# A change to a kernel

A Trainium2 kernel in raw Bass. Each change is traced through the code before it is run; then its result is given, and at the end why.

## The inputs

From the reference program:

~~~python
kernel_name = 'mk_adj_resnorm_d2_adj_r2_3a7ebd'
_drawn_inputs = setup_inputs
def setup_inputs(seed: int=0):
    np.random.seed(seed)
    _w = jnp.asarray
    def _rec_inputs():
        import jax
        import jax.numpy as jnp
        _gk = jax.random.key(seed)
        x = 7.22e-05 + 1 * jax.random.normal(jax.random.fold_in(_gk, 1), (16, 512, 128), jnp.float32)
        _a = jax.random.bernoulli(jax.random.fold_in(_gk, 2), 0.03125, (512, 512))
        _a = jnp.logical_or(_a, jnp.swapaxes(_a, -1, -2))
        _a = jnp.logical_or(_a, jnp.eye(512, dtype=bool))
        _af = _a.astype(jnp.float32)
        _af = _af * jax.random.uniform(jax.random.fold_in(_gk, 3), (512, 512), jnp.float32, 0.05, 0.000976562)
        adj = _af
        return (x, adj)
    x, adj = _rec_inputs()
    def _L0_gnn_setup():
        import jax, jax.numpy as jnp
        import numpy as np
        N_STEPS = 8
        SPATIAL_SCALE = 1.0
        key = jax.random.key(seed)
        ks = jax.random.split(key, 6)
        B, N, D = (32, 512, 128)
        x = jax.random.normal(ks[0], (B, N, D), dtype=jnp.float32)
        adj_mx = jax.random.uniform(ks[1], (N, N), dtype=jnp.float32) / N
        alpha_train = jnp.ones((N,), dtype=jnp.float32)
        w = jnp.eye(D, dtype=jnp.float32) + 0.01 * jax.random.normal(ks[2], (D, D), dtype=jnp.float32)
        d = jax.random.uniform(ks[3], (D,), dtype=jnp.float32)
        fc_in_w = jax.random.normal(ks[4], (D, D), dtype=jnp.float32) * (1.0 / np.sqrt(D))
        fc_in_b = jnp.zeros((D,), dtype=jnp.float32)
        return {'x': x, 'adj_mx': adj_mx, 'alpha_train': alpha_train, 'w': w, 'd': d, 'fc_in_w': fc_in_w, 'fc_in_b': fc_in_b, 'vt': 0}
    _L0_gnn_all = _L0_gnn_setup()
    _L0_gnn_in = {k: v for k, v in _L0_gnn_all.items() if k in ('alpha_train', 'w', 'd', 'fc_in_w', 'fc_in_b')}
    del _L0_gnn_all
    def _L1_gnn_setup():
        import jax, jax.numpy as jnp
        import numpy as np
        B, N, IN_DIM, OUT_DIM, H = (2, 2048, 128, 128, 4)
        HEAD_DIM = OUT_DIM // H
        EDGE_P = 0.01
        key = jax.random.key(seed)
        k1, k2, k3 = jax.random.split(key, 3)
        h = jax.random.normal(k1, (B, N, IN_DIM), dtype=jnp.float32)
        W = jax.random.normal(k2, (IN_DIM, 3 * OUT_DIM), dtype=jnp.float32) / np.sqrt(IN_DIM)
        adj = (jax.random.uniform(k3, (N, N)) < EDGE_P).astype(jnp.float32)
        adj = jnp.maximum(adj, jnp.eye(N, dtype=jnp.float32))
        return {'h': h, 'W': W, 'adj': adj}
    _L1_gnn_all = _L1_gnn_setup()
    _L1_gnn_in = {k: v for k, v in _L1_gnn_all.items() if k in ('W',)}
    del _L1_gnn_all
    return {'x': x, 'adj': adj, 'L0_gnn_alpha_train': _L0_gnn_in['alpha_train'], 'L0_gnn_w': _L0_gnn_in['w'], 'L0_gnn_d': _L0_gnn_in['d'], 'L0_gnn_fc_in_w': _L0_gnn_in['fc_in_w'], 'L0_gnn_fc_in_b': _L0_gnn_in['fc_in_b'], 'L1_gnn_W': _L1_gnn_in['W']}
def setup_inputs(seed=0):
    import zlib
    import numpy as np
    out = dict(_drawn_inputs(seed))
    spreads = {'L0_gnn_alpha_train': (1.0, 0.2), 'L0_gnn_fc_in_b': (0.0, 0.1)}
    factors = {}
    for name, (base, spread) in spreads.items():
        noise = np.random.default_rng([zlib.crc32(name.encode()), seed]).standard_normal(out[name].shape)
        drawn = base * np.exp(spread * noise) if base else spread * noise
        out[name] = jnp.asarray(drawn.astype(out[name].dtype))
    for name, factor in factors.items():
        out[name] = (out[name] * factor).astype(out[name].dtype)
    return out
~~~

## The kernel

This version passes the check below. Parts that the changes do not touch are left out, as marked.

~~~python
from contextlib import ExitStack
import concourse.bass as bass
from concourse import mybir
F32 = mybir.dt.float32
F32R = mybir.dt.float32r
ALU = mybir.AluOpType
ACT = mybir.ActivationFunctionType
B, N, D = 16, 512, 128
P = 128
NT = N // P
IPG = 2
NG = B // IPG
STEPS = 8
DT = 1.0 / STEPS
H = 4
HD = D // H
# ... lines 17 to 19 left out
SLOT = D + 2
RS = STEPS + 1
PW = 3
BLK = RS // PW
QUAD = 32
KS = 3 * HD
KT = KS + 2
TH = 2
L0_UNITS = (("Z", 1), ("XT", 0), ("Z", 2), ("C", 2), ("YT", 0), ("J", 0), ("YT", 1), ("J", 1))
L0_BANK = (0, 1, 0, 1, 1, 0, 0, 1)
L0_SPLIT = (("Z", 1), ("XT", 0), ("Z", 2), ("YT", 0), ("YT", 1))
UPB = len(L0_UNITS)
HPB = len(L0_SPLIT)
EPB = (L0_BANK.count(0), L0_BANK.count(1))
PE_EVENTS = [
# ... lines 35 to 37 left out
    ("S", 3, 2, 2), ("S", 3, 3, 2), ("K", 2, 0, 1), ("TR", 1, 0, 2), ("TR", 1, 1, 2), ("C", 2, 0, 0),
    ("TR", 1, 2, 2), ("TR", 1, 3, 2), ("C", 1, 0, 0), ("YT", 0, 0, 0), ("TR", 2, 0, 2), ("TR", 2, 1, 2),
    ("V", 3, 0, 1), ("S", 0, 0, 1), ("S", 0, 1, 1), ("J", 0, 0, 0), ("S", 0, 2, 1), ("TR", 2, 2, 2),
    ("S", 0, 3, 1), ("TR", 2, 3, 2), ("C", 0, 0, 0), ("S", 1, 0, 1), ("S", 1, 1, 1), ("YT", 1, 0, 0),
    ("TR", 3, 0, 2), ("TR", 3, 1, 2), ("S", 1, 2, 1), ("S", 1, 3, 1), ("TR", 3, 2, 2), ("J", 1, 0, 0),
    ("TR", 3, 3, 2), ("S", 2, 0, 1), ("S", 2, 1, 1), ("MT", 0, 0, 1), ("PV", 0, 0, 2),
]
ACT_EVENTS = [
    ("TR", 3, 3, 3), ("S", 2, 1, 2), ("OT", 0, 0, 3), ("S", 2, 2, 2), ("S", 2, 3, 2), ("Z", 1, 0, 0),
    ("X1T", 0, 0, 1), ("TR", 0, 0, 2), ("Q", 1, 0, 1), ("XT", 0, 0, 0), ("S", 3, 0, 2), ("TR", 0, 1, 2),
    ("Z", 2, 0, 0), ("S", 3, 1, 2), ("TR", 0, 2, 2), ("K", 2, 0, 1), ("TR", 0, 3, 2), ("C", 2, 0, 0),
    ("TR", 1, 0, 2), ("TR", 1, 1, 2), ("XS", 0, 0, 0), ("YT", 0, 0, 0), ("S", 3, 2, 2), ("TR", 1, 2, 2),
# ... lines 50 to 56 stand in the diff
    ("S", 2, 3, 2), ("TR", 3, 2, 3), ("LN1B", 0, 0, 1), ("TR", 3, 3, 3), ("TR", 0, 0, 2), ("TR", 0, 1, 2),
    ("Z", 1, 0, 0), ("S", 3, 0, 2), ("CB", 0, 0, 3), ("TR", 0, 2, 2), ("TR", 0, 3, 2), ("S", 3, 1, 2),
    ("QL", 1, 0, 1), ("XT", 0, 0, 0), ("Z", 2, 0, 0), ("S", 3, 2, 2), ("TR", 1, 0, 2), ("TR", 1, 1, 2),
# ... lines 60 to 66 stand in the diff
]
SP_EVENTS = [
    ("STK", 0, 0, 2), ("STK", 1, 0, 2), ("OUT", 0, 0, 4), ("STK", 2, 0, 2), ("STK", 3, 0, 2), ("XIN", 0, 0, 0),
    ("MT", 0, 0, 2),
]
PE_DRAIN = [
# ... lines 73 to 79 left out
    ("MT", 0, 0, 15), ("PV", 1, 0, 14), ("S", 2, 2, 15), ("S", 2, 3, 15), ("PV", 2, 0, 14), ("S", 3, 0, 15),
# ... lines 81 to 86 left out
ACT_DRAIN = [
# ... lines 88 to 92 left out
    ("S", 1, 0, 15), ("TR", 3, 1, 14), ("S", 1, 1, 15), ("S", 1, 2, 15), ("S", 1, 3, 15), ("MT", 0, 0, 15),
# ... lines 94 to 124 left out
def schedule(table, drain, g, j):
    if isinstance(g, int) and g == NG:
        for kind, n, i, b in drain:
            yield kind, n, i, b, b % IPG
    else:
        for kind, n, i, lag in table:
            b = g * IPG + j - lag
            if not isinstance(g, int) or b >= 0:
                yield kind, n, i, b, (j - lag) % IPG
def after_first(b):
    return not isinstance(b, int) or b > 0
# ... lines 136 to 147 left out
def gnn_kernel(nc, x, adj, alpha, w, d, fc_w, fc_b, w_qkv, out):
    with ExitStack() as ctx:
        def sb(name, shape, dt=F32):
            return ctx.enter_context(nc.sbuf_tensor(name, shape, dt))
        def sem(name):
            return ctx.enter_context(nc.semaphore(name))
        ident = sb("ident", [P, P])
        mask = sb("mask", [P, NT, N])
        maskT = sb("maskT", [P, NT, N])
        PTh = sb("PTh", [P, PW, NT, N], F32R)
# ... lines 158 to 165 stand in the diff
        alph = sb("alph", [P, NT])
        rate = sb("rate", [P, NT])
        nrate = sb("nrate", [P, NT])
        xin = sb("xin", [P, 2, NT, D])
        z = sb("z", [P, 2, PW, N], F32R)
        zh, zl = z[:, 0], z[:, 1]
        Xh = sb("Xh", [P, NT, D], F32R)
        Xl = sb("Xl", [P, NT, D], F32R)
        Yh = sb("Yh", [P, NT, D], F32R)
        Yl = sb("Yl", [P, NT, D], F32R)
        YT = sb("YT", [P, N])
        x1 = sb("x1", [P, NT, D])
        x1res = sb("x1res", [P, 2, NT, D])
        x1T = sb("x1T", [P, N])
        qh = sb("qh", [P, N], F32R)
        ql = sb("ql", [P, N], F32R)
        kh = sb("kh", [P, N], F32R)
# ... lines 183 to 194 stand in the diff
        Ml = sb("Ml", [TH * NT, P], F32R)
        E = sb("E", [P, 2, NT, N])
        ET = sb("ET", [P, H, NT, N])
        oT = sb("oT", [P, N])
        sums = sb("sums", [P, 2, H * NT])
        rec = sb("rec", [P, H * NT])
        att = sb("att", [P, NT, D])
        y = sb("y", [P, NT, D])
        stats = sb("stats", [P, 2, NT, 6])
        mv = sb("mv", [P, 2, NT, 2])
# ... lines 205 to 210 stand in the diff
        Ph = Qs[:, :, :]
        Pl = bass.AP(z, 0, [list(z[:, 0, 0, :].ap[0]), [N, NT], [1, N]])
        def bank(name):
            return ctx.enter_context(nc.psum_tensor(name, [P, N], F32))
        psL = [bank("psL0"), bank("psL1")]
        psS = [bank("psS0"), bank("psS1")]
        psE = [bank("psE0"), bank("psE1")]
        psO = bank("psO")
        psM = bank("psM")
        R_BANKS = [psL[0], psL[1], psO]
        P_BANKS = psS + psE
# ... lines 222 to 227 left out
        c_pool = sem("c_pool")
# ... lines 229 to 240 left out
        pt_hi = sem("pt_hi")
        pt_lo = sem("pt_lo")
        rt_mm = sem("rt_mm")
        rt_hi = sem("rt_hi")
# ... lines 245 to 252 stand in the diff
        ut_mm = sem("ut_mm")
        l0_ev = [sem("l0_ev0"), sem("l0_ev1")]
        x_high = sem("x_high")
        x_split = sem("x_split")
# ... lines 257 to 261 left out
        stacked = [sem(f"stacked{h}") for h in range(H)]
# ... lines 263 to 286 left out
        def f(ap):
            return ap.bitcast(F32)
# ... lines 289 to 292 left out
        def l0_unit(it, piece):
            return UPB * it + L0_UNITS.index(piece)
# ... lines 295 to 304 left out
        block = ctx.enter_context(nc.Block())
        @block.sync
        def _(sp):
# ... lines 308 to 318 left out
            def stack(dst, parts, h):
                rows = slice(h * HD, (h + 1) * HD)
                for r, part in enumerate(parts):
                    sp.dma_start(f(dst[r * HD:(r + 1) * HD, h, :]),
                                 f(part[rows, :])).then_inc(stacked[h], 16)
            def iteration(g, j):
                for kind, n, i, b, parity in schedule(SP_EVENTS, SP_DRAIN, g, j):
                    if kind == "XIN":
                        if isinstance(b, int) and b == B - 1:
                            continue
                        if after_first(b):
                            sp.wait_ge(l0_mm, l0_unit(b - 1, ("XT", 0)) + 1)
                            sp.wait_ge(x_split, b)
                        sp.dma_start(xin[:, 1 - parity:2 - parity, :, :],
                                     x_v[:, bass.ds(b + 1, 1)]).then_inc(xin_in[1 - parity], 16)
                    elif kind == "STK":
# ... lines 335 to 340 left out
                        stack(Qs, (qh, ql, qh), n)
                        if n == 0:
                            sp.wait_ge(m_ev, MPB * b + 3)
                        stack(Ks, (kh, kh, kl), n)
                    elif kind == "MT":
                        sp.wait_ge(mt_lo, b + 1)
                        for row, part in enumerate((Mh, Ml)):
                            sp.dma_start(f(Qs[KS + row:KS + row + 1, 0:TH, :]), f(part[:, :])).then_inc(mt_in, 16)
                    elif kind == "OUT":
                        sp.wait_ge(y_done, b + 1)
                        sp.dma_start(out_v[:, bass.ds(b, 1)],
# ... lines 352 to 354 left out
        @block.gpsimd
        def _(pool):
            nc.gpsimd.memset(ident[:, :], 0.0).then_inc(c_ident, 1)
            pool.wait_ge(c_ident, 1)
            nc.gpsimd.affine_select(out=ident[:, :], in_=ident[:, :], compare_op=ALU.not_equal, fill=1.0,
                                    base=0, pattern=[[-1, P]], channel_multiplier=1).then_inc(c_ident, 1)
            nc.gpsimd.memset(Rst[:, 1, 1:RS + 1, :], 0.0).then_inc(c_pool, 1)
# ... lines 362 to 376 stand in the diff
                nc.gpsimd.tensor_tensor(Pl[:, t, :], P_sb[:, t, :], f(Ph[:, t, :]),
                                        ALU.subtract).then_inc(p_lo, 1)
            def low_x(b, parity):
# ... lines 380 to 386 stand in the diff
            def inverse_root(which, count):
                pool.wait_ge(ln[which], 3 * count + 3)
                nc.gpsimd.tensor_tensor(rstd[:, which, :], var[:, which, :], minus_half[:, :],
                                        ALU.pow).then_inc(root[which], 1)
            def iteration(g, j):
                for kind, n, i, b, parity in schedule(POOL_EVENTS, POOL_DRAIN, g, j):
# ... lines 393 to 396 left out
                    elif kind == "KEEP":
                        pool.wait_ge(x1_done, b + 1)
                        if not isinstance(b, int) or b > 1:
                            pool.wait_ge(z_done, b - 1)
                        carry_waits(pool, pool_passed)
                        nc.gpsimd.tensor_copy(x1res[:, parity, :, :], x1[:, :, :]).then_inc(x1_kept, 1)
                    elif kind == "XS":
                        if not (isinstance(b, int) and b == B - 1):
                            low_x(b + 1, 1 - parity)
            run_iterations(pool, iteration)
        @block.scalar
        def _(act):
            act.wait_ge(in_alpha, 16)
            nc.scalar.activation(rate[:, :], alph[:, :], ACT.Tanh, scale=0.5).then_inc(c_act, 1)
# ... lines 411 to 429 stand in the diff
                act.wait_ge(rt_mm, c + 1)
# ... lines 431 to 439 stand in the diff
            def exponential(a, parity, h, i):
                s = s_unit(a, h, i)
                act.wait_ge(s_max, s + 1)
                if h >= TH and after_first(a):
                    act.wait_ge(t_mm, s_unit(a - 1, h, NT))
                row = Sm[:, i % 2, :]
                nc.scalar.activation(row if h < TH else E[:, h % 2, i, :], row, ACT.Exp, scale=-1.0,
                                     bias=negmax[:, h * NT + i:h * NT + i + 1],
                                     accum_out=sums[:, parity, h * NT + i:h * NT + i + 1]).then_inc(s_exp, 1)
            def iteration(g, j):
                for kind, n, i, b, parity in schedule(ACT_EVENTS, ACT_DRAIN, g, j):
                    if kind == "XS":
                        if not (isinstance(b, int) and b == B - 1):
                            split_x(1 - parity, g + parity + 1)
                    elif (kind, n) in L0_SPLIT:
                        act.wait_ge(l0_mm, l0_unit(b, (kind, n)) + 1)
                        bank = psL[L0_BANK[L0_UNITS.index((kind, n))]]
                        if kind == "YT":
                            high(bank[:, :].rearrange("p (t d) -> p t d", d=D), Yh[:, :, :]).then_inc(l0_hi, 1)
                        else:
                            high(bank[:, :], zh[:, n, :]).then_inc(l0_hi, 1)
                    elif (kind, n) in L0_UNITS:
                        act.wait_ge(l0_mm, l0_unit(b, (kind, n)) + 1)
                        bank = L0_BANK[L0_UNITS.index((kind, n))]
                        nc.scalar.activation(YT[:, :], psL[bank][:, :], ACT.Copy).then_inc(l0_ev[bank], 1)
                    elif kind == "X1T":
                        act.wait_ge(m_mm, MPB * b + 1)
                        nc.scalar.activation(x1T[:, :], psM[:, :], ACT.Copy).then_inc(m_ev, 1)
                    elif kind in ("Q", "K"):
# ... lines 469 to 473 left out
                        high(psM[:, :], dst[:, :]).then_inc(m_hi, 1)
                    elif kind == "V":
                        act.wait_ge(m_mm, MPB * b + n + 1)
                        nc.scalar.activation(V[:, parity, :, :], psM[:, :].rearrange("p (t d) -> p t d", d=D),
                                             ACT.Copy).then_inc(m_ev, 1)
                    elif kind == "S":
                        exponential(b, parity, n, i)
                    elif kind == "MT":
# ... lines 482 to 484 left out
                        nc.scalar.activation(Mh[:, :], psM[0:TH * NT, 0:P], ACT.Copy, scale=1 / SCALE).then_inc(mt_hi, 1)
                    elif kind == "TR" and n < TH:
                        act.wait_ge(t_ev[i % 2], (b * H + n) * (NT // 2) + i // 2 + 1)
                        nc.scalar.activation(ET[:, n, i, :], ET[:, n, i, :], ACT.Exp, scale=SCALE).then_inc(st_exp, 1)
                    elif kind == "TR" and not by_vector(b, i):
                        act.wait_ge(t_mm, s_unit(b, n, i) + 1)
                        nc.scalar.activation(ET[:, n, i, :], e_bank(b, n, i)[:, :], ACT.Copy).then_inc(t_ev[i % 2], 1)
                    elif kind == "OT":
                        act.wait_ge(o_mm, b + 1)
                        nc.scalar.activation(oT[:, :], psO[:, :], ACT.Copy).then_inc(o_ev, 1)
            run_iterations(act, iteration)
        @block.tensor
        def _(pe):
            mm = nc.tensor.matmul
            def repeated(ap, times):
                return bass.AP(ap.tensor, ap.offset, [list(ap.ap[0]), [0, times], list(ap.ap[-1])])
            pe.wait_ge(c_ident, 2)
            pe.wait_ge(in_w, 32)
            nc.tensor.transpose(psM[:, 0:D], w_sb[:, :], ident[:, :]).then_inc(c_pe, 1)
            pe.wait_ge(c_vec, 3)
            mm(psM[:, 0:D], wdT[:, :], wT[:, :], start=True, stop=True).then_inc(c_pe, 1)
            def recurrence(t):
                pe.wait_ge(rec_ev, t + 1)
                for c in range(t // 3 + 1):
                    k0, k1 = 3 * c, min(3 * c + 3, t + 1)
                    last = mm(R_BANKS[c][:, 0:(k1 - k0) * SLOT], Qm[:, :],
                              Rst[:, t % 2, 1 + k0:1 + k1, :], start=True, stop=True)
                last.then_inc(rec_mm, 1)
            def power(i, m):
                at = slice(m * P, (m + 1) * P)
# ... lines 515 to 517 left out
                pe.wait_ge(pt_lo, NT * (i - 1) + m + 1)
                for left, right, ready, count in ((Ph, PTh, None, 0), (Ph, PTl, pt_lo, NT * i),
                                                  (Pl, PTh, p_lo, NT)):
                    if m == 0 and ready is not None:
                        pe.wait_ge(ready, count)
                    for k in range(NT):
# ... lines 524 to 529 stand in the diff
                    last = nc.tensor.transpose(P_BANKS[m][:, t * P:(t + 1) * P],
                                               P_sb[:, t, m * P:(m + 1) * P], ident[:, :])
                    if t == NT - 1:
                        last.then_inc(pt_mm, 1)
                if t == 1:
                    pe.wait_ge(in_fc, 32)
                    pe.wait_ge(c_pool, 3)
                if t > 0:
                    recurrence(t - 1)
            for m in range(NT):
                power(1, m)
# ... lines 541 to 554 stand in the diff
                for q in range(4 * c, min(4 * c + 4, RS)):
                    last = nc.tensor.transpose(R_BANKS[c][:, (q - 4 * c) * D:(q - 4 * c + 1) * D],
# ... lines 557 to 582 stand in the diff
                return last
            def scores(a, h, i):
                s = s_unit(a, h, i)
                if i == 0:
                    pe.wait_ge(stacked[h], 6 * 16 * (a + 1))
                if isinstance(s, int) and s == 0:
                    pe.wait_ge(c_vec, 5 + NT)
                    pe.wait_ge(ones_in, 1)
                if not isinstance(s, int) or s >= 2:
                    pe.wait_ge(s_max, s - 1)
                mm(psS[i % 2][:, :], Qs[0:KS, h, i * P:(i + 1) * P], Ks[0:KS, h, :],
                   start=True, stop=True).then_inc(s_mm, 1)
            def iteration(g, j):
                for kind, n, i, b, parity in schedule(PE_EVENTS, PE_DRAIN, g, j):
                    if kind in ("X1T", "Q", "K", "V"):
                        pe.wait_ge(m_ev, MPB * b + n)
                    if kind == "XT":
                        pe.wait_ge(xin_in[parity], 16 * (g + 1))
                        if after_first(b):
                            pe.wait_ge(l0_ev[1], l0_free(b, 1, 0))
                        for t in range(NT):
                            last = nc.tensor.transpose(psL[1][:, t * P:(t + 1) * P], xin[:, parity, t, :], ident[:, :])
                        last.then_inc(l0_mm, 1)
                    elif kind == "Z":
                        if n == 1:
                            pe.wait_ge(x_split, b + 1)
                            if after_first(b):
                                pe.wait_ge(l0_ev[0], l0_free(b, 0, 0))
                        else:
                            pe.wait_ge(l0_ev[0], l0_free(b, 0, 1))
# ... lines 613 to 620 stand in the diff
                            pe.wait_ge(l0_ev[1], l0_free(b, 1, 3))
                        coefficients(b, n)
                    elif kind == "J":
                        if n == 0:
                            pe.wait_ge(l0_ev[1], l0_free(b, 1, 3))
                        else:
# ... lines 627 to 633 stand in the diff
                            if after_first(b):
                                pe.wait_ge(mt_lo, b)
                        elif n == 0:
                            pe.wait_ge(l0_ev[1], l0_free(b, 1, 2))
                        else:
                            pe.wait_ge(l0_ev[0], l0_free(b, 0, 3))
                        bank = psM if kind == "UT" else psL[L0_BANK[L0_UNITS.index((kind, n))]]
                        for t in range(NT):
                            nodes = slice(t * P, (t + 1) * P)
                            last = nc.tensor.transpose(bank[:, nodes], YT[:, nodes], ident[:, :])
                        last.then_inc(ut_mm if kind == "UT" else l0_mm, 1)
                    elif kind == "X1T":
                        pe.wait_ge(x1_done, b + 1)
                        for t in range(NT):
                            last = nc.tensor.transpose(psM[:, t * P:(t + 1) * P], x1[:, t, :], ident[:, :])
                        last.then_inc(m_mm, 1)
                    elif kind in ("Q", "K"):
                        cols = slice(0, D) if kind == "Q" else slice(D, 2 * D)
                        mm(psM[:, :], W_sb[:, cols], x1T[:, :], start=True, stop=True).then_inc(m_mm, 1)
                    elif kind == "V":
                        cols = slice(2 * D, 3 * D)
                        for t in range(NT):
                            nodes = slice(t * P, (t + 1) * P)
                            last = mm(psM[:, nodes], x1T[:, nodes], W_sb[:, cols], start=True, stop=True)
                        last.then_inc(m_mm, 1)
                    elif kind == "S":
                        scores(b, n, i)
                    elif kind == "TR":
# ... lines 662 to 670 left out
                        elif late(b, n, i) and i == 2:
                            pe.wait_ge(l0_ev[0], EPB[0] * B)
                        elif late(b, n, i) and i == 3:
                            pe.wait_ge(l0_ev[1], EPB[1] * B)
                        elif after_first(evacuated):
                            pe.wait_ge(t_ev[i % 2], evacuated)
                        if n < TH:
                            last = mm(e_bank(b, n, i)[:, :], Ks[0:KT, n, i * P:(i + 1) * P], Qs[0:KT, n, :],
                                      start=True, stop=True)
                        else:
                            for t in range(NT):
                                last = nc.tensor.transpose(e_bank(b, n, i)[:, t * P:(t + 1) * P],
                                                           E[:, n % 2, t, i * P:(i + 1) * P], ident[:, :])
                        last.then_inc(t_mm, 1)
                    elif kind == "MT":
                        pe.wait_ge(m_ev, MPB * (b + 1))
                        pe.wait_ge(s_max, s_unit(b, TH, 0))
                        nc.tensor.transpose(psM[0:TH * NT, 0:P], negmax[:, 0:TH * NT], ident[:, :]).then_inc(mt_mm, 1)
                    elif kind == "PV":
# ... lines 690 to 693 left out
                        pe.wait_ge(t_ev[n % 2], (b * H + H - 1) * (NT // 2) + n // 2 + 1)
                        for h in range(H):
                            rows = slice(h * HD, (h + 1) * HD)
                            last = mm(psO[rows, :], V[:, parity, n, rows], ET[:, h, n, :],
                                      start=n == 0, stop=n == NT - 1)
                        if n == NT - 1:
                            last.then_inc(o_mm, 1)
                    elif kind == "CB":
                        pe.wait_ge(o_ev, b + 1)
                        for t in range(NT):
# ... lines 704 to 709 stand in the diff
                            last = nc.tensor.transpose(P_BANKS[m][:, t * P:(t + 1) * P],
                                                       adj_sb[:, t, m * P:(m + 1) * P], ident[:, :])
                        last.then_inc(a_mm, 1)
            run_iterations(pe, iteration)
        @block.vector
        def _(dve):
            V_ = nc.vector
            dve.wait_ge(in_w, 32)
            V_.tensor_scalar(dclip[:, :], dcol[:, :], 0.0, 1.0, ALU.max, ALU.min).then_inc(c_vec, 1)
            dve.wait_ge(c_pe, 1)
            dve.wait_ge(c_vec, 1)
            V_.tensor_copy(wT[:, :], psM[:, 0:D]).then_inc(c_vec, 1)
            V_.tensor_scalar(wdT[:, :], psM[:, 0:D], dclip[:, 0:1], None, ALU.mult).then_inc(c_vec, 1)
            dve.wait_ge(c_ident, 2)
            dve.wait_ge(c_pool, 3)
            for par in range(2):
                V_.tensor_scalar(Rst[:, par, 0, 0:D], ident[:, :], DT, None, ALU.mult)
            V_.tensor_scalar(decay_ident[:, :], ident[:, :], 1.0 - DT, None, ALU.mult).then_inc(c_vec, 1)
            dve.wait_ge(c_vec, 4)
            dve.wait_ge(c_pe, 2)
            V_.scalar_tensor_tensor(out=Qm[:, :], in0=psM[:, 0:D], scalar=DT, in1=decay_ident[:, :],
                                    op0=ALU.mult, op1=ALU.add).then_inc(rec_ev, 1)
            dve.wait_ge(c_act, 1)
            V_.tensor_scalar(nrate[:, :], rate[:, :], -DT / 4, -DT / 4, ALU.mult, ALU.add).then_inc(r_done, 1)
            dve.wait_ge(r_done, 1)
            V_.tensor_scalar(rate[:, :], nrate[:, :], -1.0, None, ALU.mult).then_inc(r_done, 1)
            def recurrence(t):
# ... lines 737 to 739 left out
                for c in range(t // 3 + 1):
                    k0, k1 = 3 * c, min(3 * c + 3, t + 1)
                    V_.tensor_tensor(Rst[:, new, 1 + k0:1 + k1, :],
                                     R_BANKS[c][:, 0:(k1 - k0) * SLOT].rearrange("p (k s) -> p k s", s=SLOT),
                                     Rst[:, old, k0:k1, :], ALU.add)
                V_.tensor_copy(Rst[:, new, 2 + t, :], Rst[:, old, 1 + t, :]).then_inc(rec_ev, 1)
            def power_low(i, m):
                dve.wait_ge(pt_hi, i * NT + m + 1)
                V_.tensor_tensor(PTl[:, i, m, :], P_BANKS[m][:, :], f(PTh[:, i, m, :]),
                                 ALU.subtract).then_inc(pt_lo, 1)
            dve.wait_ge(r_done, 2)
            for t in range(NT):
                dve.wait_ge(in_adj[t], 16)
                V_.tensor_scalar(P_sb[:, t, :], adj_sb[:, t, :], rate[:, t:t + 1], None,
                                 ALU.mult).then_inc(r_done, 1)
                dve.wait_ge(r_done, 3 + t)
                diag = P_sb[:, t, t * P:(t + 1) * P]
                V_.scalar_tensor_tensor(out=diag, in0=ident[:, :], scalar=nrate[:, t:t + 1], in1=diag,
                                        op0=ALU.mult, op1=ALU.add).then_inc(p_sb, 1)
# ... lines 759 to 761 left out
                    recurrence(t - 1)
            for m in range(NT):
                power_low(0, m)
            recurrence(2)
# ... lines 766 to 785 stand in the diff
                dve.wait_ge(rt_hi, c + 1)
# ... lines 787 to 795 stand in the diff
            def low(bank_ap, hi, dst):
                return V_.tensor_tensor(dst, bank_ap, f(hi), ALU.subtract)
            def moments(which, count, src):
                s = ln[which]
                for t in range(NT):
                    ins = V_.bn_stats(stats[:, which, t, :], src(t))
                ins.then_inc(s, 1)
                dve.wait_ge(s, 3 * count + 1)
                carry_waits(dve, dve_passed)
                for t in range(NT):
                    ins = V_.bn_aggr(mv[:, which, t, :], stats[:, which, t, :])
                ins.then_inc(s, 1)
                dve.wait_ge(s, 3 * count + 2)
                V_.tensor_scalar(var[:, which, :], mv[:, which, :, 1], EPS, None, ALU.add).then_inc(s, 1)
            def normalise(which, count, src, dst):
                dve.wait_ge(root[which], count + 1)
                for t in range(NT):
                    ins = V_.tensor_scalar(dst(t), src(t), mv[:, which, t, 0:1],
                                           rstd[:, which, t:t + 1], ALU.subtract, ALU.mult)
                return ins
            def maximum(a, h, i):
                s = s_unit(a, h, i)
                at = h * NT + i
                dve.wait_ge(s_mm, s + 1)
                if not isinstance(s, int) or s >= 2:
                    dve.wait_ge(s_exp, s - 1)
                carry_waits(dve, dve_passed)
                V_.tensor_tensor_reduce(out=Sm[:, i % 2, :], in0=psS[i % 2][:, :], in1=mask[:, i, :],
                                        scale=-SCALE, scalar=3e38, op0=ALU.add, op1=ALU.min,
# ... lines 825 to 830 stand in the diff
                        if kind == "YT":
                            low(psL[bank][:, :].rearrange("p (t d) -> p t d", d=D), Yh[:, :, :],
# ... lines 833 to 838 stand in the diff
                    elif kind == "LN1B":
                        dve.wait_ge(x1_kept, b)
                        normalise(0, b, lambda t: psM[:, t * P:(t + 1) * P],
                                  lambda t: x1[:, t, :]).then_inc(x1_done, 1)
                    elif kind in ("QL", "KL"):
                        dve.wait_ge(m_hi, (MPB - 2) * b + n)
                        h_, l_ = {"QL": (qh, ql), "KL": (kh, kl)}[kind]
                        low(psM[:, :], h_[:, :], l_[:, :]).then_inc(m_ev, 1)
                    elif kind == "S":
                        maximum(b, n, i)
                    elif kind == "MT":
                        dve.wait_ge(mt_hi, b + 1)
                        V_.scalar_tensor_tensor(out=Ml[:, :], in0=psM[0:TH * NT, 0:P], scalar=1 / SCALE,
                                                in1=f(Mh[:, :]), op0=ALU.mult, op1=ALU.subtract).then_inc(mt_lo, 1)
                    elif kind == "TR" and n < TH:
                        if n == 0 and i == 0 and after_first(b):
                            dve.wait_ge(o_mm, b)
                        dve.wait_ge(t_mm, s_unit(b, n, i) + 1)
                        V_.tensor_tensor(ET[:, n, i, :], e_bank(b, n, i)[:, :], maskT[:, i, :],
                                         ALU.add).then_inc(t_ev[i % 2], 1)
                    elif kind == "TR" and by_vector(b, i):
                        dve.wait_ge(t_mm, s_unit(b, n, i) + 1)
                        V_.tensor_copy(ET[:, n, i, :], e_bank(b, n, i)[:, :]).then_inc(t_ev[i % 2], 1)
                    elif kind == "CB":
                        V_.reciprocal(rec[:, :], sums[:, parity, :]).then_inc(r_done, 1)
# ... lines 864 to 870 left out
                    elif kind == "LN2A":
                        dve.wait_ge(x1_kept, b + 1)
                        dve.wait_ge(c_ev, b + 1 + C_FREE)
                        V_.tensor_tensor(att[:, :, :], att[:, :, :], x1res[:, parity, :, :], ALU.add).then_inc(z_done, 1)
                        dve.wait_ge(z_done, b + 1)
                        moments(1, b, lambda t: att[:, t, :])
                    elif kind == "LN2B":
                        dve.wait_ge(y_out, 16 * b + Y_FREE)
                        normalise(1, b, lambda t: att[:, t, :], lambda t: y[:, t, :]).then_inc(y_done, 1)
                if isinstance(g, int) and g == 0 and j == 0:
                    V_.tensor_scalar(mask[:, :, :], adj_sb, 0.0, NEG, ALU.is_equal, ALU.mult).then_inc(c_vec, 1)
# ... lines 882 to 903 left out
~~~

## The check

Each version is built for the chip and then run in the instruction-level simulator with its race detector on. The run must end, and the outputs must be finite and agree with the reference within bounds. A version can fail by a data race, a semaphore race, a deadlock, NaN or inf, wrong values, a read of memory that it has not written, or a refusal by the build. The simulator fills memory that was never written with NaN and refuses most reads of bytes that still belong to an earlier tile. The race detector takes semaphore waits and drains, with what follows from them, as order. Queue order serves between TensorE's matmuls and transposes, except in the row-tile case below; on another engine it does not order a compute instruction's write after an earlier compute instruction's read, whatever the distance. It also counts as data races, when nothing orders them, two engines on one PSUM bank and 32-partition quadrant, reads included; two matmuls from different row tiles of one tiling mode into one bank and quadrant; and two Pool instructions in which different Q7 cores both read or both write the same 16 partitions, the cores being counted from each operand's start partition. A wait on an engine's compute instruction covers its earlier compute instructions. Most reads of SBUF or PSUM bytes last written under another tensor's name are refused, padding included.

## Change 1, to the kernel above

~~~diff
--- before.py
+++ after.py
@@ -50,7 +50,7 @@
     ("V", 3, 0, 1), ("TR", 1, 3, 2), ("TR", 2, 0, 2), ("S", 3, 3, 2), ("TR", 2, 1, 2), ("S", 0, 0, 1),
     ("S", 0, 1, 1), ("J", 0, 0, 0), ("TR", 2, 2, 2), ("S", 0, 2, 1), ("TR", 2, 3, 2), ("S", 0, 3, 1),
     ("YT", 1, 0, 0), ("TR", 3, 0, 2), ("S", 1, 0, 1), ("TR", 3, 1, 2), ("S", 1, 1, 1), ("S", 1, 2, 1),
-    ("S", 1, 3, 1), ("J", 1, 0, 0), ("MT", 0, 0, 1), ("TR", 3, 2, 2), ("S", 2, 0, 1),
+    ("S", 1, 3, 1), ("MT", 0, 0, 1), ("TR", 3, 2, 2), ("S", 2, 0, 1),
 ]
 DVE_EVENTS = [
     ("S", 2, 1, 2), ("LN1A", 0, 0, 1), ("TR", 2, 3, 3), ("TR", 3, 0, 3), ("TR", 3, 1, 3), ("S", 2, 2, 2),
@@ -60,7 +60,7 @@
     ("KL", 2, 0, 1), ("LN2A", 0, 0, 3), ("TR", 1, 2, 2), ("TR", 1, 3, 2), ("S", 3, 3, 2), ("YT", 0, 0, 0),
     ("LN2B", 0, 0, 3), ("TR", 2, 0, 2), ("S", 0, 0, 1), ("S", 0, 1, 1), ("S", 0, 2, 1), ("S", 0, 3, 1),
     ("TR", 2, 1, 2), ("S", 1, 0, 1), ("S", 1, 1, 1), ("YT", 1, 0, 0), ("TR", 2, 2, 2), ("S", 1, 2, 1),
-    ("S", 1, 3, 1), ("S", 2, 0, 1), ("MT", 0, 0, 1),
+    ("S", 1, 3, 1), ("J", 1, 0, 0), ("S", 2, 0, 1), ("MT", 0, 0, 1),
 ]
 POOL_EVENTS = [
     ("XS", 0, 0, 0), ("LN1A", 0, 0, 0), ("KEEP", 0, 0, 0), ("LN2A", 0, 0, 2),
@@ -158,8 +158,10 @@
         PTl = sb("PTl", [P, PW, NT, N], F32R)
         Rh = sb("Rh", [P, RS, D], F32R)
         Rl = sb("Rl", [P, RS, D], F32R)
-        rb = sb("rb", [P, BLK, D], F32R)
-        Wst = sb("Wst", [P, N], F32R)
+        biasT = sb("biasT", [P, N])
+        brow = sb("brow", [3 * QUAD + 1, D])
+        fold = sb("fold", [2 * QUAD, PW])
+        rowsum = sb("rowsum", [P, NT])
         W_sb = sb("W_sb", [P, 3 * D])
         dcol = sb("dcol", [P, 1])
         dclip = sb("dclip", [P, 1])
@@ -183,12 +185,10 @@
         kl = sb("kl", [P, N], F32R)
         Qs = sb("Qs", [P, H, N], F32R)
         Ks = sb("Ks", [P, H, N], F32R)
-        sel = Ks[:, 0:PW, 0:P]
-        spread = Ks[:, PW, 0:D]
         V = sb("V", [P, 2, NT, D])
         w_sb, wT, wdT, Qm = (x1res[:, 0, t, :] for t in range(4))
         decay_ident = x1res[:, 1, 3, :]
-        bcols = bass.AP(x1res, NT * D, [list(x1res[:, 0, 0, :].ap[0]), [3 * QUAD, BLK], [1, 3 * QUAD]])
+        bcols = x1res[:, 1, 0, 0:3 * QUAD + 1]
         Sm = sb("Sm", [P, 2, N])
         negmax = sb("negmax", [P, H * NT])
         Mh = sb("Mh", [TH * NT, P], F32R)
@@ -205,6 +205,8 @@
         var = sb("var", [P, 2, NT])
         rstd = sb("rstd", [P, 2, NT])
         minus_half = sb("minus_half", [P, NT])
+        wrow = att[0:3 * QUAD + 1, :, :].rearrange("p t d -> p (t d)")
+        wcols = [t[:, :].rearrange("p (t c) -> p t c", c=P) for t in (kh, qh, ql)]
         Rst = bass.AP(ET, 0, [list(ET[:, 0, 0, :].ap[0]), [(RS + 1) * SLOT, 2], [SLOT, RS + 1], [1, SLOT]])
         P_sb = E[:, 0, :, :]
         adj_sb = E[:, 1, :, :]
@@ -245,8 +247,8 @@
         rt_lo = sem("rt_lo")
         bias_in = sem("bias_in")
         bias_mm = sem("bias_mm")
-        bias_hi = sem("bias_hi")
-        bias_lo = sem("bias_lo")
+        bias_ev = sem("bias_ev")
+        w_sum = sem("w_sum")
         xin_in = [sem("xin_in0"), sem("xin_in1")]
         l0_mm = sem("l0_mm")
         l0_hi = sem("l0_hi")
@@ -362,15 +364,18 @@
             nc.gpsimd.memset(Rst[:, 0, 2:RS + 1, :], 0.0)
             nc.gpsimd.memset(Rst[:, 0, 1, D + 1:SLOT], 0.0).then_inc(c_pool, 1)
             nc.gpsimd.memset(Rst[:, :, 0, :], 0.0).then_inc(c_pool, 1)
-            nc.gpsimd.memset(bcols[:, :, :], 0.0).then_inc(c_pool, 1)
-            nc.gpsimd.memset(f(sel[:, :, :]), 0.0).then_inc(c_pool, 1)
-            nc.gpsimd.memset(f(spread[:, :]), 1.0 / P).then_inc(c_pool, 1)
+            nc.gpsimd.memset(bcols[:, :], 0.0).then_inc(c_pool, 1)
+            for t in (kh, qh, ql):
+                nc.gpsimd.memset(f(t[:, :]), 0.0).then_inc(c_pool, 1)
+            nc.gpsimd.memset(att[:, :, :], 0.0).then_inc(c_pool, 1)
             nc.gpsimd.memset(minus_half[:, :], -0.5).then_inc(c_pow, 1)
             pool.wait_ge(c_pow, 1)
-            pool.wait_ge(c_pool, 6)
-            for i in range(PW):
-                nc.gpsimd.memset(f(sel[:, i, :]).rearrange("p (h r) -> p h r", r=QUAD)[:, 0:3, i:RS:PW],
-                                 1.0).then_inc(c_pool, 1)
+            pool.wait_ge(c_pool, 8)
+            nc.gpsimd.memset(f(wcols[0][:, :, 0:1]), 1.0).then_inc(c_pool, 1)
+            nc.gpsimd.memset(f(wcols[1][:, :, QUAD:QUAD + 1]), 1.0).then_inc(c_pool, 1)
+            pool.wait_ge(c_pool, 10)
+            nc.gpsimd.memset(wrow[3 * QUAD:3 * QUAD + 1, :], 1.0).then_inc(c_pool, 1)
+            pool.wait_ge(c_pool, 11)
             pool.wait_ge(p_sb, NT)
             for t in range(NT):
                 pool.wait_ge(p_hi, t + 1)
@@ -380,7 +385,6 @@
                 pool.wait_ge(x_high, b + 1)
                 nc.gpsimd.tensor_tensor(Xl[:, :, :], xin[:, parity], f(Xh[:, :, :]), ALU.subtract).then_inc(x_split, 1)
             low_x(0, 0)
-            pool.wait_ge(bias_mm, 1)
             pool.wait_ge(x_split, 1)
             nc.gpsimd.memset(f(Ks[KS:KT, :, :]), 1.0).then_inc(ones_in, 1)
             pool.wait_ge(ones_in, 1)
@@ -411,19 +415,23 @@
             for t in range(NT):
                 act.wait_ge(p_sb, t + 1)
                 nc.scalar.activation(Ph[:, t, :], P_sb[:, t, :], ACT.Copy).then_inc(p_hi, 1)
+            def row_sum(t):
+                nc.scalar.activation(ET[:, H - 1, t, :], P_sb[:, t, :], ACT.Copy,
+                                     accum_out=rowsum[:, t:t + 1]).then_inc(w_sum, 1)
             def power_high(i, m):
                 act.wait_ge(pt_mm, i * NT + m + 1)
                 nc.scalar.activation(PTh[:, i, m, :], P_BANKS[m][:, :], ACT.Copy).then_inc(pt_hi, 1)
             for i in range(PW - 1):
                 for m in range(NT):
                     power_high(i, m)
+                    if i == 1 and m < NT - 1:
+                        for t in range(2 * m, min(2 * m + 2, NT)):
+                            row_sum(t)
             def split_x(parity, loads):
                 act.wait_ge(xin_in[parity], 16 * loads)
                 nc.scalar.activation(Xh[:, :, :], xin[:, parity], ACT.Copy).then_inc(x_high, 1)
             split_x(0, 1)
             power_high(2, 0)
-            act.wait_ge(bias_mm, 1)
-            nc.scalar.activation(Wst[0:3 * QUAD, :], psM[0:3 * QUAD, :], ACT.Copy).then_inc(bias_hi, 1)
             power_high(2, 1)
             for c in range(3):
                 q0, q1 = 4 * c, min(4 * c + 4, RS)
@@ -431,9 +439,6 @@
                 nc.scalar.activation(Rh[:, q0:q1, :], R_BANKS[c][:, 0:(q1 - q0) * D].rearrange(
                     "p (q d) -> p q d", d=D), ACT.Copy).then_inc(rt_hi, 1)
             power_high(2, 2)
-            act.wait_ge(bias_mm, 2)
-            nc.scalar.activation(rb[0:3 * QUAD, :, :], psM[0:3 * QUAD, 0:BLK * D].rearrange(
-                "p (q d) -> p q d", d=D), ACT.Copy).then_inc(bias_hi, 1)
             power_high(2, 3)
             def high(bank_ap, dst):
                 return nc.scalar.activation(dst, bank_ap, ACT.Copy)
@@ -524,6 +529,24 @@
                         last = mm(P_BANKS[m][:, :], left[:, k, at], right[:, i - 1, k, :],
                                   start=left is Ph and right is PTh and k == 0, stop=left is Pl and k == NT - 1)
                 last.then_inc(pt_mm, 1)
+            def bias_columns(q, pick):
+                rows = slice(q * QUAD, q * QUAD + pick.shape[0])
+                pe.wait_ge(bias_ev, (3, 7)[q])
+                n = pick.shape[1]
+                for t in range(NT):
+                    last = mm(psM[:, t * n:(t + 1) * n], wrow[rows, t * P:(t + 1) * P], pick,
+                              start=True, stop=True)
+                last.then_inc(bias_mm, 1)
+            def bias_rows(q):
+                pe.wait_ge(bias_ev, (2, 6, 9)[q])
+                for k in range(NT):
+                    for part in (PTh, PTl):
+                        last = mm(psM[0:3 * QUAD, :], wcols[q][:, k, 0:3 * QUAD], part[:, PW - 1 if q else 0, k, :],
+                                  start=k == 0 and part is PTh, stop=k == NT - 1 and part is PTl)
+                last.then_inc(bias_mm, 1)
+            def bias_constant():
+                pe.wait_ge(bias_ev, 10)
+                mm(psM[:, :], brow[:, :], wrow[:, :], start=True, stop=True).then_inc(bias_mm, 1)
             for t in range(NT):
                 pe.wait_ge(p_sb, t + 1)
                 for m in range(NT):
@@ -541,14 +564,7 @@
                 recurrence(3 + m)
             power(2, 0)
             recurrence(7)
-            pe.wait_ge(c_pool, 9)
-            for i in range(PW):
-                for k in range(NT if i else 1):
-                    for part in (PTh, PTl) if i else (spread,):
-                        last = mm(psM[0:3 * QUAD, :], sel[:, i, 0:3 * QUAD],
-                                  part[:, i - 1, k, :] if i else repeated(part[:, :], N // D),
-                                  start=i == 0, stop=i == PW - 1 and k == NT - 1 and part is PTl)
-            last.then_inc(bias_mm, 1)
+            bias_rows(0)
             power(2, 1)
             pe.wait_ge(bias_in, 2)
             for c in range(3):
@@ -557,26 +573,25 @@
                                                Rst[:, STEPS % 2, 1 + q, 0:D], ident[:, :])
                 last.then_inc(rt_mm, 1)
             power(2, 2)
-            pe.wait_ge(bias_lo, 1)
-            for q in range(BLK):
-                last = mm(psM[0:3 * QUAD, q * D:(q + 1) * D], bcols[:, q, :], ident[:, :], start=True, stop=True)
-            last.then_inc(bias_mm, 1)
+            bias_columns(0, fold[0:PW, 0:PW - 1])
+            mm(psM[0:3 * QUAD + 1, P:P + D], bcols[:, :], ident[:, :], start=True, stop=True).then_inc(bias_mm, 1)
             power(2, 3)
             pe.wait_ge(in_qkv, 16)
             pe.wait_ge(rt_lo, 3)
             def coefficients(it, block):
                 bank = psL[1 if block != 1 else 0][:, :]
-                mm(bank, rb[0:3 * QUAD, block, :], Wst[0:3 * QUAD, :], start=True, stop=False)
                 for i in range(PW):
                     k = block * PW + i
                     if block == BLK - 1 and i == PW - 1:
                         pe.wait_ge(l0_ev[0], l0_free(it, 0, 2))
-                    mm(bank, Rh[:, k, :], zh[:, i, :], start=False, stop=False)
+                    mm(bank, Rh[:, k, :], zh[:, i, :], start=i == 0, stop=False)
                     mm(bank, Rh[:, k, :], zl[:, i, :], start=False, stop=False)
                     last = mm(bank, Rl[:, k, :], zh[:, i, :], start=False, stop=block == BLK - 1 and i == PW - 1)
                 return last
-            def apply_power(bank, high, low, i, fresh):
+            def apply_power(bank, high, low, i, fresh, between=None):
                 for k in range(NT):
+                    if k == 2 and between:
+                        between()
                     mm(bank[:, :], high[:, k, :], PTh[:, i, k, :], start=fresh and k == 0, stop=False)
                     mm(bank[:, :], high[:, k, :], PTl[:, i, k, :], start=False, stop=False)
                     last = mm(bank[:, :], low[:, k, :], PTh[:, i, k, :], start=False, stop=k == NT - 1)
@@ -613,8 +628,6 @@
                         apply_power(psL[0], Xh, Xl, n - 1, True).then_inc(l0_mm, 1)
                     elif kind == "C" and n == 2:
                         pe.wait_ge(l0_ev[1], l0_free(b, 1, 1))
-                        if not after_first(b):
-                            pe.wait_ge(bias_lo, 2)
                         coefficients(b, n).then_inc(l0_mm, 1)
                     elif kind == "C":
                         if n == 0:
@@ -627,7 +640,9 @@
                             pe.wait_ge(l0_ev[0], l0_free(b, 0, 4))
                         if not after_first(b):
                             pe.wait_ge(pt_lo, PW * NT)
-                        apply_power(psL[n], Yh, Yl, PW - 1, False).then_inc(l0_mm, 1)
+                        first = isinstance(g, int) and g == 0 and j == 0
+                        apply_power(psL[n], Yh, Yl, PW - 1, False,
+                                    bias_constant if first and n else None).then_inc(l0_mm, 1)
                     elif kind in ("YT", "UT"):
                         if kind == "UT":
                             pe.wait_ge(l0_ev[1], l0_free(b + 1, 1, 0))
@@ -704,6 +719,14 @@
                             last = nc.tensor.transpose(psO[:, t * P:(t + 1) * P],
                                                        oT[:, t * P:(t + 1) * P], ident[:, :])
                         last.then_inc(c_mm, 1)
+                    if isinstance(g, int) and g == 0 and j == 0:
+                        if (kind, n) == ("YT", 0):
+                            pe.wait_ge(pt_lo, PW * NT)
+                            bias_rows(1)
+                        elif (kind, n) == ("J", 0):
+                            bias_columns(1, fold[QUAD:QUAD + 2 * PW, :])
+                        elif (kind, n) == ("YT", 1):
+                            bias_rows(2)
                 if isinstance(g, int) and g == 0 and j == 0:
                     for m in range(NT):
                         for t in range(NT):
@@ -766,20 +789,40 @@
             for m in range(NT):
                 power_low(1, m)
                 recurrence(3 + m)
+            dve.wait_ge(c_pool, 11)
+            dve.wait_ge(w_sum, NT)
+            V_.tensor_copy(wcols[0][:, :, 1:2], rowsum[:, :]).then_inc(bias_ev, 1)
+            dve.wait_ge(bias_ev, 1)
+            V_.tensor_tensor(wcols[0][:, :, 2:3], rowsum[:, :], f(wcols[0][:, :, 1:2]),
+                             ALU.subtract).then_inc(bias_ev, 1)
             power_low(2, 0)
             recurrence(7)
-            dve.wait_ge(c_pool, 4)
             dve.wait_ge(rec_ev, STEPS + 1)
             last_r = Rst[:, STEPS % 2]
-            for h in range(3):
-                k_cols = bass.AP(x1res, bcols.offset + h * QUAD,
-                                 [list(bcols.ap[0]), [3 * QUAD + PW, BLK], [1, PW]])
-                ins = V_.tensor_copy(k_cols, last_r[:, 1:1 + RS, D].rearrange("p (q i) -> p q i", i=PW))
-            ins.then_inc(bias_in, 1)
+            blocks = last_r[:, 1:1 + RS, D].rearrange("p (q i) -> p q i", i=PW)
+            placed = bcols[:, 0:3 * QUAD].rearrange("p (q r) -> p q r", r=QUAD)
+            for at, k in ((0, 1), (1, 2), (2, 2), (3 * QUAD, 0)):
+                V_.tensor_copy(bcols[:, at:at + 1], last_r[:, 1 + k:2 + k, D])
+            V_.tensor_copy(placed[:, 1:BLK, 0:PW], blocks[:, 1:BLK, :])
+            V_.tensor_copy(placed[:, 1:BLK, PW:2 * PW], blocks[:, 1:BLK, :]).then_inc(bias_in, 1)
             V_.tensor_tensor(last_r[:, 1, 0:D], last_r[:, 1, 0:D], ident[:, :], ALU.add).then_inc(bias_in, 1)
-            dve.wait_ge(bias_hi, 1)
-            V_.tensor_tensor(Wst[QUAD:2 * QUAD, :], psM[QUAD:2 * QUAD, :], f(Wst[QUAD:2 * QUAD, :]),
-                             ALU.subtract).then_inc(bias_lo, 1)
+            V_.tensor_tensor(fold[QUAD:QUAD + 2 * PW, :], ident[QUAD:QUAD + 2 * PW, QUAD:QUAD + PW],
+                             ident[QUAD:QUAD + 2 * PW, QUAD + PW:QUAD + 2 * PW], ALU.add)
+            V_.tensor_copy(fold[0:PW, 0:1], ident[0:PW, 0:1])
+            V_.tensor_tensor(fold[0:PW, 1:2], ident[0:PW, 1:2], ident[0:PW, 2:3], ALU.add)
+            def bias_row(done, rows):
+                dve.wait_ge(bias_mm, done)
+                V_.tensor_copy(wrow[rows, :], psM[rows, :]).then_inc(bias_ev, 1)
+            def bias_split(q, done):
+                dve.wait_ge(bias_mm, done)
+                n = 3 - (q == 1)
+                at = q * QUAD + 3 - n
+                cols = psM[:, 0:NT * n].rearrange("p (t i) -> p t i", i=n)
+                high_, low_ = wcols[q][:, :, at:at + n], wcols[q][:, :, at + PW:at + PW + n]
+                V_.tensor_copy(high_, cols).then_inc(bias_ev, 1)
+                dve.wait_ge(bias_ev, (0, 4, 8)[q])
+                V_.tensor_tensor(low_, cols, f(high_), ALU.subtract).then_inc(bias_ev, 1)
+            bias_row(1, slice(0, PW))
             power_low(2, 1)
             for c in range(3):
                 q0, q1 = 4 * c, min(4 * c + 4, RS)
@@ -787,9 +830,8 @@
                 V_.tensor_tensor(Rl[:, q0:q1, :], R_BANKS[c][:, 0:(q1 - q0) * D].rearrange("p (q d) -> p q d", d=D),
                                  f(Rh[:, q0:q1, :]), ALU.subtract).then_inc(rt_lo, 1)
             power_low(2, 2)
-            dve.wait_ge(bias_hi, 2)
-            V_.tensor_tensor(rb[2 * QUAD:3 * QUAD, :, :], psM[2 * QUAD:3 * QUAD, 0:BLK * D].rearrange(
-                "p (q d) -> p q d", d=D), f(rb[2 * QUAD:3 * QUAD, :, :]), ALU.subtract).then_inc(bias_lo, 1)
+            bias_split(1, 3)
+            V_.tensor_copy(brow[:, :], psM[0:3 * QUAD + 1, P:P + D]).then_inc(bias_ev, 1)
             power_low(2, 3)
             V_.memset(y[:, :, :], 0.0).then_inc(y_out, Y_FREE)
             V_.memset(negmax[:, :], 0.0).then_inc(c_ev, C_FREE)
@@ -825,6 +867,15 @@
                                         accum_out=negmax[:, at:at + 1]).then_inc(s_max, 1)
             def iteration(g, j):
                 for kind, n, i, b, parity in schedule(DVE_EVENTS, DVE_DRAIN, g, j):
+                    if isinstance(g, int) and g == 0 and j == 0:
+                        if (kind, n) == ("YT", 1):
+                            bias_row(4, slice(QUAD, QUAD + 2 * PW))
+                            bias_split(2, 5)
+                        elif (kind, n) == ("J", 1):
+                            bias_row(6, slice(2 * QUAD, 2 * QUAD + 2 * PW))
+                            dve.wait_ge(bias_mm, 7)
+                            V_.tensor_copy(biasT[:, :], psM[:, :]).then_inc(bias_ev, 1)
+                            dve.wait_ge(bias_ev, 11)
                     if (kind, n) in L0_SPLIT:
                         dve.wait_ge(l0_hi, HPB * b + L0_SPLIT.index((kind, n)) + 1)
                         bank = L0_BANK[L0_UNITS.index((kind, n))]
@@ -833,6 +884,10 @@
                                 Yl[:, :, :]).then_inc(l0_ev[bank], 1)
                         else:
                             low(psL[bank][:, :], zh[:, n, :], zl[:, n, :]).then_inc(l0_ev[bank], 1)
+                    elif kind == "J":
+                        dve.wait_ge(l0_mm, l0_unit(b, (kind, n)) + 1)
+                        bank = L0_BANK[L0_UNITS.index((kind, n))]
+                        V_.tensor_tensor(YT[:, :], psL[bank][:, :], biasT[:, :], ALU.add).then_inc(l0_ev[bank], 1)
                     elif kind == "LN1A":
                         dve.wait_ge(ut_mm, b + 1)
                         moments(0, b, lambda t: psM[:, t * P:(t + 1) * P])
~~~

### Trace

1. Hunks in order.
- ACT list loses ("J",1); DVE list gains it after ("S",1,3,1).
- `rb`, `Wst`, `sel` and `spread` go. `biasT`, `brow`, `fold` and `rowsum` arrive. `bcols` becomes `x1res[:, 1, 0, 0:97]`.
- `wrow` aliases att; `wcols` alias kh, qh, ql.
- Semaphores `bias_hi`/`bias_lo` become `bias_ev`/`w_sum`.
- Pool: new memsets; c_pool now runs to 11; the bias_mm wait before the Ks ones is dropped.
- ACT: four `row_sum`; the two bias evacuations go.
- PE: `bias_columns`, `bias_rows`, `bias_constant`; `coefficients` starts at i == 0; hooks in iteration g=0, j=0.
- DVE: column and row copies, splits, J handler.

2. Space. Per partition, 1536 + 2048 bytes leave, and 2048 + 512 + 12 + 16 arrive. The total shrinks.

3. Is c_pool counted properly? Rst gives 1, 2, 3; bcols 4; kh, qh, ql 5 to 7; att 8. After the wait for 8, the two ones columns give 9 and 10. After the wait for 10, the row at partition 96 gives 11. That row's operand starts at partition 96, so its cores differ from those of the att memset; the waits for 8 and 10 separate them, and the wait for 11 separates it from what follows. PE's own wait on c_pool is now only for 3.

4. bias_mm on PE: rows(0) 1, columns(0) 2, the bcols product 3, rows(1) 4, columns(1) 5, rows(2) 6, constant 7. bias_ev on DVE: rowsum high 1, low 2, bias_row(1) 3, split(1) 4 and 5, brow 6, bias_row(4) 7, split(2) 8 and 9, bias_row(6) 10, biasT 11. PE waits 2/6/9 for rows, 3/7 for columns and 10 for the constant. The DVE split waits are 4 and 8. All match, and each semaphore has one incrementing engine.

5. Can the prologue hang? DVE waits for w_sum 4 after power_low(1,3). ACT issues row sums after power_high(1,0), t=0,1, and after power_high(1,1), t=2,3; m=2 gives an empty range. PE reaches rows(0) after recurrence(7), with bias_ev 2 already due. DVE then does power_low(2,0), recurrence(7), bias_in 2, and waits for bias_mm 1. PE does power(2,1), power(2,2), and columns(0) on bias_ev 3. DVE waits for bias_mm 3 after power_low(2,2). No cycle.

6. First iteration. PE: YT0, then pt_lo 12, rows(1) on 6; J0, columns(1) on 7; YT1, rows(2) on 9; J1 with the constant at k == 2 on 10. DVE at ("YT",1): bias_mm 4 gives 7, bias_mm 5 gives 8 and 9, then the low split of YT1. J0 on PE does not need that low split; its own inputs are from YT0. At ("J",1) DVE has bias_mm 6, gives 10, waits for 7, copies, waits for 11. The constant sits before J1's last matmuls, and DVE waits for J1's l0_mm only afterwards. Events of positive lag have negative b and are skipped. This closes without a cycle.

7. Does moving J1 to DVE block steady state? DVE J1 waits for PE J1, which precedes PE ("S",2,0,1). The next DVE event is S(2,0), which already depended on PE passing J1. So nothing new is required of PE before that point. ACT merely loses a wait. All J have lag 0, so the drain holds none.

8. psM hazards. rows(0) overwrites what DVE read for Qm, and PE has waited on rec_ev. Each later writer waits on the reader of the earlier value: 3, 6, 7, 9, 10. The first UT waits for `l0_free(b + 1, 1, 0)` on l0_ev[1], which includes DVE's J1, after the biasT read. columns(0) uses columns 0:8 and the bcols product 128:256 of the same bank; each is complete in one matmul, so cleared written-bits do no harm.

9. Row tiles. columns(0) has K=3 at partition 0; its successor has K=128, another tiling mode. columns(1) has K=6 at partition 32, with rows(1) finished and evacuated before it (7) and rows(2) held for 9. No two row tiles of one mode meet unordered in psM: columns(0) and columns(1) share a mode, and PE's waits for bias_ev 6 and 7, which DVE raises after its wait for bias_mm 3, order them.

10. Aliases. Rst covers 2 × 10 × 130 = 2600 elements of ET; row_sum writes from 3 × 2048 = 6144. A DVE copy there later is ordered by w_sum. P_sb was awaited through p_sb, diagonal included. kh, qh, ql are rewritten only after m_mm of Q or K, later on PE than bias_rows. att is rewritten by DVE CB, after bias_mm 7. `bcols` does not touch Qm at [0,3] or decay_ident at [1,3]. Ks no longer holds `sel`, so the dropped Pool wait has no subject.

11. Unwritten bytes? wcols are zeroed over all columns, so 0:96 is finite. wrow rows 3..31, 38..63 and 70..95 come from the att memset. brow gets all 97 rows. fold is read at [0:3, 0:2] and [32:38, 0:3], both written before bias_ev 3.

12. Values. rows(0) on columns (1, rowsum hi, rowsum lo) with P gives P1 and the two parts of P²1. Their coefficients are r1, r2, r2 in columns 0, 1, 2; r0 goes to 96 beside the ones row. columns(0) with fold gives P1 and P²1; split(1) puts high at 33, 34 and low at 36, 37, with ones at 32. P³ (index 2) gives powers 3, 4, 5, against `placed` blocks at 32 and 35. columns(1) adds rows r and r+3; split(2) uses 64..66 and 67..69, for powers 6, 7, 8. The bias is added once, after the last Horner step, so dropping it from every block is right.

13. YT. DVE J1 writes it after l0_mm J1, hence after PE's YT1 transposes, which followed ACT's J0 by l0_ev[0]. The next writer, ACT C2, still waits on PE. Bank 1's l0_ev still gets four increments per batch element, kept apart by PE's waits.

14. Operands. `low_` takes one PSUM input; partitions start at 0, 32, 64 or 96; Pool touches no PSUM. `V_.tensor_copy(wcols[0][:, :, 1:2], rowsum[:, :])` pairs [128,4,1] with [128,4], as does the subtraction after it. Element counts agree; whether the builder insists on equal rank is not shown, and the Trainium skill does not say.

15. Weighing: no race, cycle, unwritten byte or wrong coefficient was found. The riskiest new access is DVE's write of YT together with biasT's read of psM, closed by `dve.wait_ge(bias_mm, 7)`, the l0_mm wait, and the l0_ev[1] wait in UT. The remaining doubt is the rank difference in step 14. The forecast is a pass.

Verdict before the run: it passes the check (chance of passing: 82 in 100).

### Result

The version passed the check.

## Why change 1 passed

A near version failed with a data race:

~~~text
RaceCondition: Serialization hazard (Pool instruction with Q7 core 6 writing SBUF partitions 96-111 then Pool instruction with Q7 core 0 writing SBUF partitions 96-111): the earlier instruction is Pool instruction #19 and engine Pool is only synchronized with Pool instructions through #17 when the current instruction issues; two Q7 cores both reading, or both writing, the same 16 SBUF partitions at the same time can corrupt data and hang the Pool engine (seen on trn2 hardware). Make the Pool engine wait for the earlier instruction's completion before it issues the current one.
Earlier instruction:
[cut]
~~~

From that version to this one (the hunks that bear on the fault; 6 others are left out):

~~~diff
--- before.py
+++ after.py
@@ -374,5 +374,7 @@
             nc.gpsimd.memset(f(wcols[0][:, :, 0:1]), 1.0).then_inc(c_pool, 1)
             nc.gpsimd.memset(f(wcols[1][:, :, QUAD:QUAD + 1]), 1.0).then_inc(c_pool, 1)
+            pool.wait_ge(c_pool, 10)
             nc.gpsimd.memset(wrow[3 * QUAD:3 * QUAD + 1, :], 1.0).then_inc(c_pool, 1)
+            pool.wait_ge(c_pool, 11)
             pool.wait_ge(p_sb, NT)
             for t in range(NT):
~~~

The easiest place to break is the Pool prologue. `wcols[0]` and `wcols[1]` are written from partition 0, so core 6 writes partitions 96-111. `wrow[3 * QUAD:3 * QUAD + 1, :]` starts at partition 96, so core 0 writes there. The deciding rule comes from the check and the message: two Q7 cores both writing the same 16 partitions need a completion wait between the instructions, even when the tensors differ. The GPSIMD page adds that Pool program order is no barrier between cores.

`pool.wait_ge(c_pool, 8)` covers the memset of `att`, but not the two column memsets behind it. They bring the count to 9 and 10, and `pool.wait_ge(c_pool, 10)` holds the row memset until both are complete. The near version lacked that line. Its #19, with Pool synchronized only through #17, is likely the `wcols[1]` memset, and the later instruction the `wrow` memset.

`pool.wait_ge(c_pool, 11)` guards the other side. The `Pl` subtraction starts at partition 0 and again uses core 6 on 96-111, while `p_sb` and `p_hi` say nothing about the row memset. A version with only this line missing was not run.

On a chip. No chip run of this version is shown, and a pass in the simulator leaves that open.

The trace in hindsight. The forecast was right. Step 3 decided it: it placed the row memset on other cores because it "starts at partition 96" and gave the waits for 8, 10 and 11 as what orders it. It named only the `att` memset as the other party; the two column memsets are what the wait for 10 is for. The build settles step 14's doubt about [128,4,1] against [128,4]. Step 8 rests on the left-out body of `l0_free`, step 7 on drain tables printed only in part, and step 10 on the left-out wait before Q and K.

To carry over. When a Pool prologue gains an instruction whose operand starts at another partition, recount the cores against its Pool neighbours on both sides, whatever tensors they touch, and find a completion wait covering the nearest one.
